# A change to a kernel

A Trainium2 kernel in Tile for eight cores. Each change is traced through the code before it is run; then its result is given, and at the end why.

## The inputs

From the reference program:

~~~python
kernel_name = 'mk_flamingo_gated_d1_seqx_r4_3ae2ac'
~~~

The reference program's inputs, by name, type and shape, before any split over the cores:

~~~text
x: bfloat16 [8, 512, 256]
ctx_1024: bfloat16 [8, 512, 256]
g_xattn: bfloat16 [1]
g_ffn: bfloat16 [1]
L0_xattn_Wq: bfloat16 [256, 256]
L0_xattn_bq: bfloat16 [256]
L0_xattn_Wk: bfloat16 [256, 256]
L0_xattn_bk: bfloat16 [256]
L0_xattn_Wv: bfloat16 [256, 256]
L0_xattn_bv: bfloat16 [256]
L0_xattn_Wo: bfloat16 [256, 256]
L0_xattn_bo: bfloat16 [256]
L0_ffn_clip_x: bfloat16 [1]
L0_ffn_clip_down: bfloat16 [1]
L0_ffn_w_gate: bfloat16 [704, 256]
L0_ffn_w_up: bfloat16 [704, 256]
L0_ffn_w_down: bfloat16 [256, 704]
~~~

## The kernel

This version passes the check below.

~~~python
import contextlib
import ml_dtypes
import numpy as np
import concourse.bass as bass
import concourse.tile as tile
from concourse import mybir
from concourse.libnrt import CoreAddress, get_dma_mask_from_physical, logical_to_physical_core_id
F32 = mybir.dt.float32
BF16 = mybir.dt.bfloat16
F16 = mybir.dt.float16
I8 = mybir.dt.int8
ALU = mybir.AluOpType
ACT = mybir.ActivationFunctionType
AX = mybir.AxisListType
ENG = mybir.EngineType
MAGIC = 12582912.0
C16 = 1536.0
ALL = ("core_a", "core_b", "hbm")
GRP = [list(range(8))]
def input_shard_spec():
    return {"x": (None, ALL, None), "ctx_1024": (None, ALL, None)}
def kernel(tc, ins, outs):
    nc = tc.nc
    out = outs[0]
    x, ctx = ins["x"], ins["ctx_1024"]
    V, S, G, T = nc.vector, nc.scalar, nc.gpsimd, nc.tensor
    cm = np.zeros((128, 132), np.float32)
    p = np.arange(128)
    cm[:, :128] = np.eye(128)
    cm[:, 128] = (p % 32) < 16
    cm[:, 129] = (p % 32) >= 16
    cm[:, 130] = -cm[:, 129]
    cdram = nc.inline_tensor(cm)
    bdram = nc.inline_tensor(np.eye(128).astype(ml_dtypes.bfloat16))
    es = contextlib.ExitStack()
    with es:
        cp = es.enter_context(tc.sbuf_pool(name="const", bufs=1))
        wp = es.enter_context(tc.sbuf_pool(name="work", bufs=1))
        ps = es.enter_context(tc.psum_pool(name="ps", bufs=1))
        psc_ctx = tc.psum_pool(name="psc", bufs=1)
        psc = psc_ctx.__enter__()
        cx = cp.tile([128, 4, 256], BF16, name="cx")
        xt = cp.tile([128, 4, 256], BF16, name="xt")
        identb = cp.tile([128, 128], BF16, name="identb")
        cst = cp.tile([128, 132], F32, name="cst")
        w_sb = {n: cp.tile([128, 2, 256], BF16, name="w" + n) for n in ("Wq", "Wk", "Wv", "Wo")}
        def ld_w(eng, n):
            eng.dma_start(out=w_sb[n][:], in_=ins["L0_xattn_" + n][:, :].rearrange("(c p) n -> p c n", p=128))
        nc.sync.dma_start(out=cx[:], in_=ctx[:, :, :].flatten().rearrange("(t p d) -> p t d", p=128, d=256))
        nc.scalar.dma_start(out=identb[:], in_=bdram[:])
        ld_w(nc.sync, "Wk")
        nc.sync.dma_start(out=xt[:], in_=x[:, :, :].flatten().rearrange("(t p d) -> p t d", p=128, d=256))
        nc.sync.dma_start(out=cst[:], in_=cdram[:])
        ld_w(nc.sync, "Wq")
        ld_w(nc.sync, "Wv")
        wgu = cp.tile([128, 2, 6, 256], BF16, name="wgu")
        wd = cp.tile([128, 2, 704], BF16, name="wd")
        for i, n in enumerate(("L0_ffn_w_gate", "L0_ffn_w_up")):
            nc.sync.dma_start(out=wgu[:, i, 0:5, :], in_=ins[n][0:640, :].rearrange("(c p) d -> p c d", p=128))
            nc.sync.dma_start(out=wgu[0:64, i, 5, :], in_=ins[n][640:704, :])
        nc.sync.dma_start(out=wd[:], in_=ins["L0_ffn_w_down"][:, :].rearrange("(c p) i -> p c i", p=128))
        ld_w(nc.sync, "Wo")
        bq3 = cp.tile([1, 2, 256], BF16, name="bq3")
        nc.scalar.dma_start(out=bq3[:, 1, :], in_=ins["L0_xattn_bk"][:].unsqueeze(0))
        nc.scalar.dma_start(out=bq3[:, 0, :], in_=ins["L0_xattn_bq"][:].unsqueeze(0))
        bo = cp.tile([128, 256], BF16, name="bo")
        bvb = cp.tile([128, 256], BF16, name="bvb")
        sc4 = cp.tile([128, 4], BF16, name="sc4")
        identf = cst[:, :128]
        identh = cp.tile([128, 128], F16, name="identh")
        one1 = cp.tile([1, 128], BF16, name="one1")
        tbf = cp.tile([128, 256], F32, name="tbf")
        tbh = cp.tile([128, 2, 256], F16, name="tbh")
        th512 = cp.tile([128, 1], F32, name="th512")
        ones16 = cp.tile([128, 1], F16, name="ones16")
        negc = cp.tile([128, 1], F32, name="negc")
        mhalf = cp.tile([128, 4], F32, name="mhalf")
        c16 = cp.tile([128, 1], F32, name="c16")
        dummy = cp.tile([128, 1], F32, name="dummy")
        Qbd = wp.tile([128, 4, 8, 4, 64], F16, name="Qbd")
        wkd = cp.tile([128, 2, 16, 2, 16], BF16, name="wkd")
        wqd = cp.tile([128, 2, 16, 2, 16], BF16, name="wqd")
        bqkd = cp.tile([1, 2, 16, 2, 16], BF16, name="bqkd")
        bqkf = cp.tile([128, 2, 4], F32, name="bqkf")
        front = wp.tile([128, 8192], F16, name="front", tag="E3")
        mKA = front[:, 0:1024].rearrange("p (i k q b) -> p i k q b", i=16, k=2, q=4)
        mKB = front[:, 1024:2048].rearrange("p (i k q b) -> p i k q b", i=16, k=2, q=4)
        xnT = front[:, 2048:4096].rearrange("p (a c t) -> p a c t", a=2, c=2)
        mV = front[0:64, 4096:6144].rearrange("p (b d) -> p b d", b=8)
        KA = wp.tile([128, 8, 16, 2, 4, 8], F16, name="KA")
        KB = wp.tile([128, 8, 16, 2, 4, 8], F16, name="KB")
        Vs = wp.tile([128, 4, 8, 256], F16, name="Vs")
        def dup_w(dst, n, eng):
            for d in range(2):
                eng.tensor_copy(out=dst[:, :, :, d, :], in_=w_sb[n][:].rearrange("p c (h d) -> p c h d", d=16))
        with tc.manual_schedule(engines={ENG.PE, ENG.Activation, ENG.DVE, ENG.Pool}):
            wz = cp.tile([128, 512], BF16, name="wz")
            def warm(n, tag="m"):
                pw = (ps if tag == "m" else psc).tile([128, 512], F32, name="pw", tag=tag, bufs=4 if tag == "m" else 2)
                for _ in range(n):
                    T.matmul(pw[:], lhsT=wz[:, 0:128], rhs=wz[:], start=True, stop=True)
            V.memset(wz[:], 0.0)
            G.memset(negc[:], -3.0)
            G.memset(one1[:], 1.0)
            G.memset(ones16[:], 1.0)
            S.activation(out=dummy[:], in_=negc[:], func=ACT.Exp)
            V.memset(Qbd[:, 0:3], 0.0)
            nc.gpsimd.dma_start(out=bvb[:], in_=ins["L0_xattn_bv"][:].partition_broadcast(128))
            for i, n in enumerate(("g_xattn", "g_ffn", "L0_ffn_clip_x", "L0_ffn_clip_down")):
                nc.gpsimd.dma_start(out=sc4[:, i:i + 1], in_=ins[n][:].partition_broadcast(128))
            nc.gpsimd.dma_start(out=bo[:], in_=ins["L0_xattn_bo"][:].partition_broadcast(128))
            G.memset(mhalf[:], -0.5)
            G.memset(Qbd[:, 3], 0.0)
            G.memset(c16[:], C16)
            warm(7)
            cT = wp.tile([128, 2, 512], BF16, name="cT")
            ptc = []
            for dc in range(2):
                pt = ps.tile([128, 512], BF16, name="ptc", tag="m", bufs=4)
                for t in range(4):
                    T.transpose(pt[:, t * 128:(t + 1) * 128], cx[:, t, dc * 128:(dc + 1) * 128], identb[:])
                ptc.append(pt)
            dup_w(wkd, "Wk", V)
            S.copy(out=cT[:, 0], in_=ptc[0][:])
            V.tensor_copy(out=cT[:, 1], in_=ptc[1][:])
            for d in range(2):
                V.tensor_copy(out=bqkd[:, :, :, d, :], in_=bq3[:, 0:2].rearrange("p c (h d) -> p c h d", d=16))
            pb0 = psc.tile([128, 2, 4], F32, name="pb0", tag="sc", bufs=2)
            for i in range(2):
                for qd in range(4):
                    T.matmul(pb0[:, i, qd:qd + 1], lhsT=bqkd[:, i, qd * 4:qd * 4 + 4].rearrange("p a b c -> p (a b c)"), rhs=one1[:, 0:1], start=True, stop=True)
            V.tensor_copy(out=bqkf[:], in_=pb0[:])
            st1 = wp.tile([128, 4, 6], F32, name="st1")
            mv = wp.tile([128, 4, 2], F32, name="mv1")
            ve1 = wp.tile([128, 4], F32, name="ve1")
            rs = wp.tile([128, 4], F32, name="rs1")
            for t in range(4):
                V.bn_stats(out=st1[:, t, :], in_=xt[:, t, :])
            for t in range(4):
                V.bn_aggr(out=mv[:, t, :], in_=st1[:, t, :])
            V.tensor_scalar(out=ve1[:], in0=mv[:, :, 1], scalar1=1e-5, scalar2=None, op0=ALU.add)
            for t in range(4):
                G.tensor_tensor(out=rs[:, t:t + 1], in0=ve1[:, t:t + 1], in1=mhalf[:, t:t + 1], op=ALU.pow)
            bqs = cp.tile([128, 4], F32, name="bqs")
            for qd in range(4):
                pk = ps.tile([128, 8, 2, 2, 16], F32, name="pk", tag="m", bufs=4)
                for dc in range(2):
                    T.matmul(pk[:], lhsT=wkd[:, dc, qd * 4:qd * 4 + 4].rearrange("p a b c -> p (a b c)"), rhs=cT[:, dc, :], start=dc == 0, stop=dc == 1)
                for kp, m_ in enumerate((mKA, mKB)):
                    S.activation(out=m_[:, :, :, qd, :].rearrange("p i k b -> p b k i"), in_=pk[:, :, kp], func=ACT.Identity, bias=bqkf[:, 1, qd:qd + 1])
            V.tensor_scalar(out=bqs[:], in0=bqkf[:, 0, :], scalar1=0.25, scalar2=None, op0=ALU.mult)
            ccm = tc.collective(replica_groups=GRP, shared_outs=[KA[:], KB[:], Vs[:]], sems=3)
            cc = ccm.__enter__()
            flat = "p r i k q b -> p r (i k q b)"
            for K_, m_, sem in ((KA, mKA, cc.sems[0]), (KB, mKB, cc.sems[1])):
                inc = cc.remote_dma_broadcast_einops(K_[:].rearrange(flat), m_.rearrange("p i k q b -> p (i k q b)"), remote_sem=sem, repeat="R p f -> S p R f")
                cc.wait_inc(sem, inc, acquire=[K_[:]])
            xn = wp.tile([128, 4, 256], F32, name="xn")
            for t in range(4):
                V.tensor_scalar(out=xn[:, t, :], in0=xt[:, t, :], scalar1=mv[:, t, 0:1], scalar2=rs[:, t:t + 1],
                                op0=ALU.subtract, op1=ALU.mult)
            dup_w(wqd, "Wq", G)
            warm(3)
            pts = [ps.tile([128, 512], F32, name="pt", tag="m", bufs=4) for dc in range(2)]
            for t in range(4):
                for dc in range(2):
                    T.transpose(pts[dc][:, t * 128:(t + 1) * 128], xn[:, t, dc * 128:(dc + 1) * 128], identf)
            for dc in range(2):
                S.copy(out=xnT[:, 0, dc, :], in_=pts[dc][:])
                V.tensor_tensor(out=xnT[:, 1, dc, :], in0=pts[dc][:], in1=xnT[:, 0, dc, :], op=ALU.subtract)
            warm(2)
            V.tensor_copy(out=identh[:], in_=identf)
            th = cp.tile([128, 4], F32, name="th")
            S.activation(out=th[:, 0:2], in_=sc4[:, 0:2], func=ACT.Tanh)
            S.activation(out=th[:, 2:4], in_=sc4[:, 2:4], func=ACT.Tanh, scale=0.5)
            pqs = []
            for qd in range(4):
                pq = ps.tile([128, 512], F32, name="pq", tag="m", bufs=4)
                n = 0
                for hl in range(2):
                    for dc in range(2):
                        T.matmul(pq[:], lhsT=wqd[:, dc, qd * 4:qd * 4 + 4].rearrange("p a b c -> p (a b c)"), rhs=xnT[:, hl, dc, :], start=n == 0, stop=n == 3)
                        n += 1
                pqs.append(pq)
            def q1(qd):
                qh = front[:, 6144 + 512 * (qd % 2):6656 + 512 * (qd % 2)]
                tq_ = wp.tile([128, 512], F32, name="qt", tag="qf", bufs=2)
                S.activation(out=qh, in_=pqs[qd][:], func=ACT.Identity, scale=0.25, bias=bqs[:, qd:qd + 1])
                G.tensor_scalar(out=tq_[:], in0=qh, scalar1=cst[:, 130:131], scalar2=bqs[:, qd:qd + 1], op0=ALU.mult, op1=ALU.add)
                return tq_
            def q2(qd, tq_):
                qs = front[:, 7168 + 512 * (qd % 2):7680 + 512 * (qd % 2)]
                V.scalar_tensor_tensor(out=qs, in0=pqs[qd][:], scalar=0.25, in1=tq_[:], op0=ALU.mult, op1=ALU.add)
                for hh in range(4):
                    o = Qbd[32 * hh:32 * hh + 32, qd, :, hh, :]
                    i_ = qs[32 * hh:32 * hh + 32, :].rearrange("p (b q) -> p b q", b=8)
                    if hh == 3:
                        S.copy(out=o, in_=i_)
                    else:
                        (G if hh == 2 else V).tensor_copy(out=o, in_=i_)
            t0_ = q1(0)
            t1_ = q1(1)
            q2(0, t0_)
            t0_ = q1(2)
            q2(1, t1_)
            t1_ = q1(3)
            q2(2, t0_)
            q2(3, t1_)
            def vproj(i):
                pv = ps.tile([128, 256], F32, name="pv", tag="m", bufs=4)
                for dc in range(2):
                    T.matmul(pv[:], lhsT=cT[:, dc, i * 128:i * 128 + 128], rhs=w_sb["Wv"][:, dc, :], start=dc == 0, stop=dc == 1)
                for j in range(2):
                    V.tensor_tensor(out=mV[:, 2 * i + j, :], in0=pv[64 * j:64 * j + 64, :], in1=bvb[64 * j:64 * j + 64, :], op=ALU.add)
            def vsend():
                inc = 0
                for kc in range(4):
                    inc += cc.remote_dma_broadcast_einops(Vs[:, kc].rearrange("p b d -> p (b d)"), mV[kc * 16:kc * 16 + 16].rearrange("p b d -> p (b d)"),
                                                          remote_sem=cc.sems[2], repeat="R p f -> S (R p) f")
                cc.wait_inc(cc.sems[2], inc, acquire=[Vs[:]])
                ccm.__exit__(None, None, None)
            par = cp.tile([128, 2], F32, name="par")
            V.tensor_scalar(out=par[:], in0=cst[:, 128:130], scalar1=1.0 / 512, scalar2=None, op0=ALU.mult)
            V.tensor_scalar(out=th512[:], in0=th[:, 0:1], scalar1=512.0, scalar2=None, op0=ALU.mult)
            sg = cp.tile([128, 2], F32, name="sg")
            V.tensor_scalar(out=sg[:], in0=th[:, 2:4], scalar1=1.0, scalar2=0.5 / 127.0, op0=ALU.add, op1=ALU.mult)
            idx_ = cp.tile([128, 128], F32, name="idx_")
            idh_ = cp.tile([128, 128], F32, name="idh_")
            V.tensor_scalar(out=idx_[:], in0=identf, scalar1=sg[:, 0:1], scalar2=-1.0, op0=ALU.mult, op1=ALU.mult)
            V.tensor_scalar(out=idh_[:], in0=identf, scalar1=sg[:, 1:2], scalar2=None, op0=ALU.mult)
            def kview(kc, qd, b):
                return (KA, KB)[kc // 2][:, :, :, kc % 2, qd, b].rearrange("p r i -> p (r i)")
            E = [wp.tile([128, 8, 1024], F16, name=f"E{kc}") for kc in range(4)]
            rr = wp.tile([128, 4, 64], F32, name="rr")
            rb = wp.tile([128, 4, 1, 64], F16, name="rb")
            am = wp.tile([128, 14], F32, name="am")
            ainv = wp.tile([128, 14], F32, name="ainv")
            pS = {}
            def scores(s):
                kc, b = divmod(s, 8)
                pe = psc.tile([128, 1024], F32, name="pe", tag="sc", bufs=2)
                for qd in range(4):
                    if s == 0:
                        warm(4 if qd < 2 else 3)
                    T.matmul(pe[:, qd * 256:(qd + 1) * 256], lhsT=kview(kc, qd, b),
                             rhs=Qbd[:, qd, b].rearrange("p a q -> p (a q)"), start=True, stop=True)
                w = 512 if s == 31 else 1024
                for o in range(0, 1024, w):
                    S.activation(out=E[kc][:, b, o:o + w], in_=pe[:, o:o + w], func=ACT.Exp, bias=negc[:])
            def pre(eng, kc, b):
                pp = wp.tile([128, 1024], F16, name="pp", bufs=2)
                eng.tensor_tensor(out=pp[:], in0=E[kc][:, b], in1=E[kc][:, b + 1], op=ALU.add)
                return pp[:]
            def sums(kc, src, first=False, last=False):
                if first:
                    pS[kc] = ps.tile([128, 64], F32, name="pS", tag="m", bufs=4)
                for g in range(16):
                    T.matmul(pS[kc][:], lhsT=identh[:], rhs=src[:, g * 64:(g + 1) * 64], start=first and g == 0, stop=last and g == 15)
            po2 = {}
            def av(kc, b):
                if b // 2 not in po2:
                    po2[b // 2] = ps.tile([128, 2, 2, 2, 64], F32, name="po", tag="m", bufs=4)
                po = po2[b // 2]
                for half in range(2):
                    for j in range(4):
                        hp = half * 4 + j
                        T.matmul(po[32 * j:32 * j + 32, half, :, b % 2, :], lhsT=Vs[:, kc, b, 32 * hp:32 * hp + 32],
                                 rhs=E[kc][:, b, hp * 128:hp * 128 + 128],
                                 start=kc == 0 and b % 2 == 0 and half == 0,
                                 stop=kc == 3 and b % 2 == 1 and half == 1, tile_position=(0, 32 * j))
            def recips(kc):
                V.reciprocal(out=rr[:, kc], in_=pS[kc][:])
                V.tensor_scalar(out=rb[:, kc, 0, :], in0=rr[:, kc], scalar1=th512[:], scalar2=None, op0=ALU.mult)
            def mult(eng, kc, b):
                ev = E[kc][:, b].rearrange("p (g q) -> p g q", q=64)
                eng.tensor_tensor(out=ev, in0=ev, in1=rb[:, kc].to_broadcast([128, 16, 64]), op=ALU.mult)
            okh = wp.tile([128, 4, 64], F16, name="okh")
            cnt = wp.tile([128, 2], F16, name="cnt")
            okn = wp.tile([1, 1], mybir.dt.int32, name="okn")
            def guard(k0, k1):
                V.tensor_scalar(out=okh[:, k0:k1], in0=rr[:, k0:k1], scalar1=1.0 / 6.0e4, scalar2=None, op0=ALU.is_ge)
                V.scalar_tensor_tensor(out=okh[:, k0:k1], in0=rr[:, k0:k1], scalar=50.0, in1=okh[:, k0:k1], op0=ALU.is_le, op1=ALU.mult,
                                       accum_out=cnt[:, k0 // 3:k0 // 3 + 1])
            def wquant(i, c):
                if i < 2:
                    tq = wp.tile([128, 256], F16, name="tq", bufs=2)
                    src, sc = wgu[:, i, c, :], ainv[:, i * 6 + c:i * 6 + c + 1]
                else:
                    tq = wp.tile([128, 704], F16, name="tq2")
                    src, sc = wd[:, c, :], ainv[:, 12 + c:13 + c]
                G.tensor_scalar(out=tq[:], in0=src, scalar1=sc, scalar2=C16, op0=ALU.mult, op1=ALU.add)
                G.tensor_scalar(out=src, in0=tq[:], scalar1=1.0, scalar2=-C16, op0=ALU.mult, op1=ALU.add)
            def bias_prep():
                G.tensor_scalar(out=tbf[:], in0=bo[:], scalar1=th[:, 0:1], scalar2=0.0, op0=ALU.mult, op1=ALU.add)
                G.tensor_copy(out=tbh[:, 0, :], in_=tbf[:])
                G.tensor_tensor(out=tbh[:, 1, :], in0=tbf[:], in1=tbh[:, 0, :], op=ALU.subtract)
            wjobs = [(i, c) for i in range(2) for c in range(6)] + [(2, 0), (2, 1)]
            pend = {}
            EARLY = {18: (0, 0), 20: (0, 2), 23: (1, 0), 26: (1, 2), 28: (2, 0), 31: (2, 2)}
            G.memset(wgu[64:128, :, 5, :], 0.0)
            for s in range(32):
                kc, b = divmod(s, 8)
                scores(s)
                if s < 4:
                    vproj(s)
                if b in (5, 6):
                    sums(kc, pend[kc, 2 * b - 10], first=b == 5)
                elif kc and b == 0:
                    sums(kc - 1, pend[kc - 1, 4])
                elif kc and b == 1:
                    sums(kc - 1, pend[kc - 1, 6], last=True)
                if s in (0, 5, 12):
                    i0, i1, w_ = {0: (0, 6, wgu[:, 0]), 5: (6, 12, wgu[:, 1]), 12: (12, 14, wd[:])}[s]
                    V.tensor_reduce(out=am[:, i0:i1], in_=w_, axis=AX.X, op=ALU.max, apply_absolute_value=True)
                    V.tensor_scalar(out=am[:, i0:i1], in0=am[:, i0:i1], scalar1=1e-30, scalar2=1.0 / 127.0, op0=ALU.max, op1=ALU.mult)
                    V.reciprocal(out=ainv[:, i0:i1], in_=am[:, i0:i1])
                if kc and b == 0:
                    pend[kc - 1, 6] = pre(V, kc - 1, 6)
                if b == 4:
                    pend[kc, 2] = pre(V, kc, 2)
                if b == 6:
                    pend[kc, 4] = pre(V, kc, 4)
                if kc and b == 2:
                    recips(kc - 1)
                if 10 <= s < 18:
                    mult(V, 0, s - 10)
                elif 18 <= s < 24:
                    mult(V, 1, s - 18)
                elif 26 <= s < 32:
                    mult(V, 2, s - 26)
                if s == 29:
                    guard(0, 3)
                if s in EARLY:
                    kc_, b_ = EARLY[s]
                    av(kc_, b_)
                    av(kc_, b_ + 1)
                if s == 0:
                    bias_prep()
                if s == 4:
                    vsend()
                if b == 2:
                    pend[kc, 0] = pre(G, kc, 0)
                elif s in (19, 21):
                    mult(G, 1, 6 + (s == 21))
                elif s in (27, 29):
                    mult(G, 2, 6 + (s == 29))
                elif wjobs and s >= 3:
                    wquant(*wjobs.pop(0))
            assert not wjobs, wjobs
            wguT = wp.tile([128, 2, 2, 640], BF16, name="wguT")
            wmix = wp.tile([128, 2, 2, 64], BF16, name="wmix")
            wdT = wp.tile([128, 6, 256], BF16, name="wdT")
            def wguT_make(i):
                for dc in range(2):
                    pt = ps1.tile([128, 1024], BF16, name="ptw", tag="s1", bufs=4)
                    for c in range(6):
                        T.transpose(pt[:, c * 128:(c + 1) * 128], wgu[:, i, c, dc * 128:(dc + 1) * 128], identb[:])
                    (V.tensor_copy if dc else S.copy)(out=wguT[:, i, dc], in_=pt[:, 0:640])
                    (V.tensor_copy if dc else S.copy)(out=wmix[:, dc, i], in_=pt[:, 640:704])
            def wdT_make(ic):
                n = 128 if ic < 5 else 64
                pt = ps.tile([128, 256], BF16, name="ptd", tag="m", bufs=4)
                for c in range(2):
                    T.transpose(pt[:n, c * 128:(c + 1) * 128], wd[:, c, ic * 128:ic * 128 + n], identb[:])
                S.copy(out=wdT[:n, ic, :], in_=pt[:n, :])
            sums(3, pend[3, 4])
            sums(3, E[3][:, 6])
            sums(3, E[3][:, 7], last=True)
            recips(3)
            guard(3, 4)
            mult(V, 3, 0)
            mult(G, 3, 2)
            rest = [(kc, b) for b in range(4, 8) for kc in range(3)]
            for a_ in rest:
                av(*a_)
            pf = psc.tile([1, 1], F32, name="pf", tag="sc", bufs=2)
            for i in range(2):
                T.matmul(pf[:], lhsT=cnt[:, i:i + 1], rhs=ones16[:], start=i == 0, stop=i == 1)
            S.copy(out=okn[:], in_=pf[:])
            mult(V, 3, 1)
            NB = 3
            warm(3, "sc")
            OT = wp.tile([128, 2, 4, 2, 128], F16, name="OT")
            O32 = wp.tile([128, 4, 2, 128], F32, name="O32")
            xc = wp.tile([128, 4, 256], F32, name="xc")
            x1 = xc
            xn2 = wp.tile([128, 4, 256], F32, name="xn2", tag="xn")
            mxr = wp.tile([128, 4], F32, name="mxr")
            mx4 = wp.tile([128, 4], F32, name="mx4")
            st2 = wp.tile([128, 4, 6], F32, name="st2")
            mv2 = wp.tile([128, 4, 2], F32, name="mv2")
            ve2 = wp.tile([128, 4], F32, name="ve2")
            rs2 = wp.tile([128, 4], F32, name="rs2")
            py = {}
            px2 = {}
            def exact_softmax():
                mx5 = wp.tile([128, 5, 64], F32, name="mx5", tag="cT")
                mxp = mx5[:, 4]
                sd = xn2
                def rescore(kc, b):
                    pe = psc.tile([128, 1024], F32, name="pe", tag="sc", bufs=2)
                    for qd in range(4):
                        T.matmul(pe[:, qd * 256:(qd + 1) * 256],
                                 lhsT=(KA, KB)[kc // 2][:, :, :, kc % 2, qd, bass.ds(b, 1)].rearrange("p r i o -> p (r i o)"),
                                 rhs=Qbd[:, qd, bass.ds(b, 1)].rearrange("p o a q -> p (o a q)"), start=True, stop=True)
                    return pe
                V.memset(mx5[:], -3.0e38)
                with tc.For_i(0, 16, hint_engines=()) as i_:
                        b = i_ % 8
                        for kc in range(4):
                            pe = rescore(kc, b)
                            V.tensor_reduce(out=mxp, in_=pe[:].rearrange("p (g q) -> p q g", q=64), axis=AX.X, op=ALU.max)
                            V.tensor_tensor(out=mx5[:, kc], in0=mx5[:, kc], in1=mxp, op=ALU.max)
                            V.tensor_tensor(out=sd[:].rearrange("p t (g q) -> p (t g) q", q=64), in0=pe[:].rearrange("p (g q) -> p g q", q=64),
                                            in1=mx5[:, kc].unsqueeze(1).to_broadcast([128, 16, 64]), op=ALU.subtract)
                            S.activation(out=E[kc][:, bass.ds(b, 1)].rearrange("p o f -> p (o f)"), in_=sd[:].rearrange("p t d -> p (t d)"), func=ACT.Exp)
                for kc in range(4):
                    V.tensor_reduce(out=mxp, in_=E[kc][:].rearrange("p b (g q) -> p q b g", q=64), axis=AX.XY, op=ALU.add)
                    V.reciprocal(out=rr[:, kc], in_=mxp)
                    V.tensor_scalar(out=rb[:, kc, 0, :], in0=rr[:, kc], scalar1=th512[:], scalar2=None, op0=ALU.mult)
                    nb = 8 if kc < 3 else NB
                    e_ = E[kc][:, 0:nb].rearrange("p b (g q) -> p (b g) q", q=64)
                    V.tensor_tensor(out=e_, in0=e_, in1=rb[:, kc].to_broadcast([128, nb * 16, 64]), op=ALU.mult)
                osb = KA[:].rearrange("p r i k q b -> p (r i k q b)").bitcast(F32)[:, 0:2048].rearrange("p (b h r q) -> p b h r q", b=8, h=2, r=2)
                with tc.For_i(0, 8, hint_engines=()) as b:
                    pd = psc.tile([128, 2, 512], F32, name="pe", tag="sc", bufs=2)
                    for half in range(2):
                        for kc in range(3):
                            T.matmul(pd[:, half, :], lhsT=Vs[:, kc, bass.ds(b, 1), half * 128:half * 128 + 128].rearrange("p o d -> p (o d)"),
                                     rhs=E[kc][:, bass.ds(b, 1), half * 512:half * 512 + 512].rearrange("p o f -> p (o f)"), start=kc == 0, stop=kc == 2)
                        for j in range(4):
                            V.tensor_copy(out=osb[32 * j:32 * j + 32, bass.ds(b, 1), half].rearrange("p o r q -> p (o r q)"), in_=pd[32 * j:32 * j + 32, half, j * 128:j * 128 + 128])
                for bp in range(4):
                    for half in range(2):
                        V.tensor_copy(out=po2[bp][:, half].rearrange("p r b q -> p b r q"), in_=osb[:, 2 * bp:2 * bp + 2, half])
            flag = nc.values_load(okn[:])
            with tc.If(flag < 128 * 256):
                exact_softmax()
            psc_ctx.__exit__(None, None, None)
            ps1 = es.enter_context(tc.psum_pool(name="ps1", bufs=1, reuse_waits="tile"))
            def o_sel0(bp):
                S.activation(out=O32[:, bp], in_=po2[bp][:, :, 0].rearrange("p h b q -> p h (b q)"), func=ACT.Copy, scale=par[:, 0:1])
            def o_sel1(bp):
                V.scalar_tensor_tensor(out=O32[:, bp], in0=po2[bp][:, :, 1].rearrange("p h b q -> p h (b q)"), scalar=par[:, 1:2],
                                       in1=O32[:, bp], op0=ALU.mult, op1=ALU.add)
            def o_hi(bp):
                S.copy(out=OT[:, 0, bp], in_=O32[:, bp])
            def o_lo(eng, bp):
                eng.tensor_tensor(out=OT[:, 1, bp], in0=O32[:, bp], in1=OT[:, 0, bp], op=ALU.subtract)
            def wo_pre(bp):
                py[bp] = ps1.tile([128, 256], F32, name="py", tag="s1", bufs=4)[:]
                T.matmul(py[bp], lhsT=identb[:], rhs=xt[:, bp, :], start=True, stop=False)
                for hl in range(2):
                    T.matmul(py[bp], lhsT=identh[:], rhs=tbh[:, hl, :], start=False, stop=False)
            def wo(bp, hl):
                for half in range(2):
                    T.matmul(py[bp], lhsT=OT[:, hl, bp, half, :], rhs=w_sb["Wo"][:, half, :], start=False, stop=hl + half == 2)
            def bn(t):
                V.bn_stats(out=st2[:, t, :], in_=py[t])
            def aggr(t):
                V.bn_aggr(out=mv2[:, t, :], in_=st2[:, t, :])
                V.tensor_scalar(out=ve2[:, t:t + 1], in0=mv2[:, t, 1:2], scalar1=1e-5, scalar2=None, op0=ALU.add)
                G.tensor_tensor(out=rs2[:, t:t + 1], in0=ve2[:, t:t + 1], in1=mhalf[:, t:t + 1], op=ALU.pow)
                S.activation(out=xc[:, t, :], in_=py[t], func=ACT.Identity, scale=-1.0, bias=mv2[:, t, 0:1])
            def ln2b(t):
                V.tensor_reduce(out=mxr[:, t:t + 1], in_=xc[:, t, :], axis=AX.X, op=ALU.max, apply_absolute_value=True)
            def ln2c(t):
                G.tensor_scalar(out=xn2[:, t, :], in0=xc[:, t, :], scalar1=rs2[:, t:t + 1], scalar2=0.0, op0=ALU.mult, op1=ALU.add)
                for dc in range(2):
                    if t == 0:
                        px2[dc] = ps.tile([128, 512], F32, name="px2", tag="m", bufs=4)
                    T.transpose(px2[dc][:, t * 128:(t + 1) * 128], xn2[:, t, dc * 128:(dc + 1) * 128], identf)
            def av2(bp):
                av(3, 2 * bp)
                av(3, 2 * bp + 1)
            mult(V, 3, 3)
            mult(V, 3, 4)
            mult(V, 3, 5)
            mult(G, 3, 7)
            av2(0)
            av2(1)
            o_sel0(0)
            o_sel0(1)
            o_sel1(0)
            mult(V, 3, 6)
            wo_pre(0)
            wo_pre(1)
            av2(2)
            o_hi(0)
            o_lo(G, 0)
            o_sel0(2)
            o_sel1(1)
            av2(3)
            o_hi(1)
            o_lo(G, 1)
            o_sel0(3)
            o_sel1(2)
            wo_pre(2)
            wo(0, 0)
            wo_pre(3)
            wo(0, 1)
            o_hi(2)
            o_sel1(3)
            o_lo(V, 2)
            o_hi(3)
            wo(1, 0)
            wo(1, 1)
            bn(0)
            o_lo(V, 3)
            aggr(0)
            wo(2, 0)
            wo(2, 1)
            bn(1)
            aggr(1)
            wo(3, 0)
            wo(3, 1)
            bn(2)
            ln2b(0)
            aggr(2)
            ln2c(0)
            bn(3)
            ln2b(1)
            aggr(3)
            ln2c(1)
            ln2b(2)
            ln2b(3)
            V.scalar_tensor_tensor(out=mx4[:], in0=mxr[:], scalar=1e-30, in1=rs2[:], op0=ALU.max, op1=ALU.mult)
            wguT_make(0)
            def allmax(part, n, nm):
                g8 = wp.tile([128, 8, n], F32, name="g8" + nm)
                with tc.collective(replica_groups=GRP, shared_outs=[g8[:]], sems=1) as cc:
                    (recv,) = cc.sems
                    inc = cc.remote_dma_broadcast_einops(g8[:], part, remote_sem=recv, repeat="R p f -> S p R f")
                    if nm == "x":
                        during_x()
                    cc.wait_inc(recv, inc, acquire=[g8[:]])
                m1 = wp.tile([128, 1], F32, name="m1" + nm)
                V.tensor_reduce(out=m1[:], in_=g8[:].rearrange("p r f -> p (r f)"), axis=AX.X, op=ALU.max)
                pm = ps.tile([128, 128], F32, name="pm" + nm, tag="m", bufs=4)
                T.matmul(pm[:], lhsT=m1[:].to_broadcast([128, 128]), rhs=(idx_ if nm == "x" else idh_)[:], start=True, stop=True)
                m2 = wp.tile([128, 1], F32, name="m2" + nm)
                V.tensor_reduce(out=m2[:], in_=pm[:], axis=AX.X, op=ALU.min if nm == "x" else ALU.max)
                return m2
            def during_x():
                ln2c(2)
                ln2c(3)
                wguT_make(1)
                S.activation(out=dummy[:], in_=negc[:], func=ACT.Silu)
                warm(2)
            sx = allmax(mx4[:], 4, "x")
            for t in range(4):
                G.tensor_scalar(out=xc[:, t, :], in0=xc[:, t, :], scalar1=-1.0, scalar2=mv2[:, t, 0:1], op0=ALU.mult, op1=ALU.add)
            eva = wp.tile([128, 4, 8, 256], BF16, name="eva", tag="KA")
            ev = [eva[:, t] for t in range(4)]
            isx = wp.tile([128, 1], F32, name="isx")
            V.reciprocal(out=isx[:], in_=sx[:])
            xq = [wp.tile([128, 512], F16, name=f"xq{dc}") for dc in range(2)]
            xq8 = wp.tile([128, 2, 512], I8, name="xq8", tag="E0")
            warm(4)
            V.tensor_scalar(out=xq8[:, 0], in0=px2[0][:], scalar1=isx[:], scalar2=None, op0=ALU.mult)
            S.activation(out=xq8[:, 1], in_=px2[1][:], func=ACT.Copy, scale=isx[:])
            for dc in range(2):
                V.tensor_copy(out=xq[dc][:], in_=xq8[:, dc])
            sgu = wp.tile([128, 12], F32, name="sgu")
            V.tensor_scalar(out=sgu[:], in0=am[:, 0:12], scalar1=sx[:], scalar2=-1.0, op0=ALU.mult, op1=ALU.mult)
            h = wp.tile([128, 6, 512], F32, name="h", tag="E1")
            hm = wp.tile([128, 6], F32, name="hm")
            G.memset(hm[:], 1e-30)
            G.memset(h[64:128, 5, :], 0.0)
            swdB = wp.tile([128, 256], F32, name="swdB")
            sl = wp.tile([128, 6, 512], F32, name="sl", tag="E2")
            us = wp.tile([128, 2, 512], F32, name="us", tag="E3")
            def hmax(k):
                m = 128 if k < 5 else 64
                V.tensor_reduce(out=hm[:m, k:k + 1], in_=h[:m, k, :], axis=AX.X, op=ALU.max, apply_absolute_value=True)
            for ic in (5, 0, 1, 2, 3, 4):
                pl, tg = (ps1, "s1") if ic % 2 == 0 else (ps, "m")
                pg = [pl.tile([128, 512], F32, name="pg", tag=tg, bufs=4)[:] for _ in range(2 if ic < 5 else 1)]
                for i in range(len(pg)):
                    for dc in range(2):
                        w_ = wguT[:, i, dc, ic * 128:ic * 128 + 128] if ic < 5 else wmix[:, dc].rearrange("p i c -> p (i c)")
                        T.matmul(pg[i], lhsT=w_, rhs=xq[dc][:], start=dc == 0, stop=dc == 1)
                n = 128 if ic < 5 else 64
                up = pg[1] if ic < 5 else pg[0][64:128]
                S.activation(out=sl[:n, ic], in_=pg[0][:n, :], func=ACT.Silu, scale=sgu[:n, ic:ic + 1])
                if ic in (0, 2):
                    S.activation(out=us[:, ic // 2], in_=up, func=ACT.Copy, scale=sgu[:, 6 + ic:7 + ic])
                    G.tensor_tensor(out=h[:, ic, :], in0=us[:, ic // 2], in1=sl[:, ic], op=ALU.mult)
                else:
                    V.scalar_tensor_tensor(out=h[:n, ic, :], in0=up, scalar=sgu[:n, 6 + ic:7 + ic], in1=sl[:n, ic],
                                           op0=ALU.mult, op1=ALU.mult)
                for k in {5: (5,), 1: (0, 1), 3: (2, 3), 4: (4,)}.get(ic, ()):
                    hmax(k)
            pb = ps.tile([128, 256], F32, name="pb", tag="m", bufs=4)
            for c in range(2):
                T.matmul(pb[:, c * 128:(c + 1) * 128], lhsT=am[:, 12 + c:13 + c].to_broadcast([128, 128]), rhs=identf, start=True, stop=True)
            V.tensor_scalar(out=swdB[:], in0=pb[:], scalar1=th[:, 1:2], scalar2=None, op0=ALU.mult)
            for ic in range(6):
                wdT_make(ic)
            warm(5)
            sh = allmax(hm[:], 6, "h")
            warm(3)
            ish = wp.tile([128, 1], F32, name="ish")
            V.reciprocal(out=ish[:], in_=sh[:])
            mine = [wp.tile([128, 256], BF16, name=f"mine{t}", tag=("tq2", "cT", "xq0", "xq1")[t]) for t in range(4)]
            hqa = wp.tile([128, 4, 6, 128], F16, name="hqa", tag="E2")
            hq8 = wp.tile([128, 4, 6, 128], I8, name="hq8", tag="E3")
            def q8(eng, t, i0=0, i1=6):
                hv = h[:, i0:i1, t * 128:(t + 1) * 128]
                if eng is S:
                    S.activation(out=hq8[:, t, i0:i1], in_=hv, func=ACT.Copy, scale=ish[:])
                else:
                    eng.tensor_scalar(out=hq8[:, t, i0:i1], in0=hv, scalar1=ish[:], scalar2=None, op0=ALU.mult)
            def c8(eng, t, i0=0, i1=6):
                (S.copy if eng is S else eng.tensor_copy)(out=hqa[:, t, i0:i1], in_=hq8[:, t, i0:i1])
            def ffn2(t):
                pds[t] = pd = ps.tile([128, 256], F32, name="pd", tag="m", bufs=4)
                for ic in range(6):
                    n = 128 if ic < 5 else 64
                    T.matmul(pd[:], lhsT=hqa[:n, t, ic, :], rhs=wdT[:n, ic, :], start=ic == 0, stop=ic == 5)
            def fin(t, pd):
                td = wp.tile([128, 256], F32, name="td", bufs=2)
                V.scalar_tensor_tensor(out=td[:], in0=pd[:], scalar=sh[:], in1=swdB[:], op0=ALU.mult, op1=ALU.mult)
                V.tensor_tensor(out=mine[t][:], in0=td[:], in1=x1[:, t, :], op=ALU.add)
            pds = {}
            q8(V, 0, 0, 3)
            q8(S, 0, 3, 6)
            c8(V, 0, 0, 3)
            c8(V, 0, 3, 6)
            ffn2(0)
            q8(S, 1)
            q8(S, 3)
            q8(V, 2)
            c8(G, 1)
            ffn2(1)
            fin(0, pds[0])
            c8(V, 2)
            c8(S, 3)
            ffn2(2)
            fin(1, pds[1])
            ffn2(3)
            fin(2, pds[2])
            fin(3, pds[3])
        with tc.manual_schedule(engines={ENG.Pool}):
            with tc.collective(replica_groups=GRP, shared_outs=[eva[:]], sems=4) as cc:
                for arm in tc.SwitchCoreId([ENG.Pool, ENG.SP, ENG.Activation], n=128):
                    rank = arm.logical % 8
                    phys = [logical_to_physical_core_id(arm.logical - rank + r, arm.node_id_4) for r in range(8)]
                    root = CoreAddress.from_physical(phys[0])
                    if rank:
                        mask = get_dma_mask_from_physical(int(arm) % 128, phys[0])
                        for t in range(4):
                            cc.remote_dma(ev[t][:, rank, :], mine[t][:], remote_sem=cc.sems[t], pid=root.pnc, routing_id=root.rid, dma_engine_mask=mask)
                    if not rank:
                        cc.wait_entry_barrier(synchronizes=[eva[:]])
                        inc = sum(bin(get_dma_mask_from_physical(phys[r], phys[0])).count("1") for r in range(1, 8))
                        for t in range(4):
                            for c in range(2):
                                nc.gpsimd.dma_start(out=out[2 * t + c, 0:64, :], in_=mine[t][64 * c:64 * c + 64, :])
                        for t in range(4):
                            cc.wait_inc(cc.sems[t], inc, acquire=[ev[t]])
                        ov = out[:, :, :].rearrange("(t c) (r q) d -> c t q r d", c=2, r=8)
                        for t in range(4):
                            for c in range(2):
                                eng = nc.sync if c else nc.scalar
                                eng.dma_start(out=ov[c, t][:, 1:8, :], in_=ev[t][64 * c:64 * c + 64, 1:8, :])
~~~

## The check

Each version is built for the chip and then run in the instruction-level simulator with its race detector on. The run must end, and the outputs must be finite and agree with the reference within bounds. A version can fail by a data race, a semaphore race, a deadlock, NaN or inf, wrong values, a read of memory that it has not written, or a refusal by the build. The simulator fills memory that was never written with NaN and refuses most reads of bytes that still belong to an earlier tile. Tile gives a tile its slot at its first write; tiles of one tag take their slots in the order in which the code first writes them, while other ready work may be reordered; a deadlock over slots is found when the kernel is built. The race detector takes semaphore waits and drains, with what follows from them, as order. Queue order serves between TensorE's matmuls and transposes, except in the row-tile case below; on another engine it does not order a compute instruction's write after an earlier compute instruction's read, whatever the distance. It also counts as data races, when nothing orders them, two engines on one PSUM bank and 32-partition quadrant, reads included; two matmuls from different row tiles of one tiling mode into one bank and quadrant; and two Pool instructions in which different Q7 cores both read or both write the same 16 partitions, the cores being counted from each operand's start partition. A wait on an engine's compute instruction covers its earlier compute instructions. Most reads of SBUF or PSUM bytes last written under another tensor's name are refused, padding included.

## Change 1, to the kernel above

~~~diff
--- before.py
+++ after.py
@@ -350,13 +350,12 @@
             wguT = wp.tile([128, 2, 2, 640], BF16, name="wguT")
             wmix = wp.tile([128, 2, 2, 64], BF16, name="wmix")
             wdT = wp.tile([128, 6, 256], BF16, name="wdT")
-            def wguT_make(i):
-                for dc in range(2):
-                    pt = ps1.tile([128, 1024], BF16, name="ptw", tag="s1", bufs=4)
-                    for c in range(6):
-                        T.transpose(pt[:, c * 128:(c + 1) * 128], wgu[:, i, c, dc * 128:(dc + 1) * 128], identb[:])
-                    (V.tensor_copy if dc else S.copy)(out=wguT[:, i, dc], in_=pt[:, 0:640])
-                    (V.tensor_copy if dc else S.copy)(out=wmix[:, dc, i], in_=pt[:, 640:704])
+            def wguT_pe(i, pt, dc):
+                for c in range(6):
+                    T.transpose(pt[:, c * 128:(c + 1) * 128], wgu[:, i, c, dc * 128:(dc + 1) * 128], identb[:])
+            def wguT_cp(cp_, i, pt, dc):
+                cp_(out=wguT[:, i, dc], in_=pt[:, 0:640])
+                cp_(out=wmix[:, dc, i], in_=pt[:, 640:704])
             def wdT_make(ic):
                 n = 128 if ic < 5 else 64
                 pt = ps.tile([128, 256], BF16, name="ptd", tag="m", bufs=4)
@@ -379,7 +378,9 @@
             S.copy(out=okn[:], in_=pf[:])
             mult(V, 3, 1)
             NB = 3
-            warm(3, "sc")
+            pw0 = psc.tile([128, 2, 1024], BF16, name="pw0", tag="sc", bufs=2)
+            for dc in range(2):
+                wguT_pe(0, pw0[:, dc], dc)
             OT = wp.tile([128, 2, 4, 2, 128], F16, name="OT")
             O32 = wp.tile([128, 4, 2, 128], F32, name="O32")
             xc = wp.tile([128, 4, 256], F32, name="xc")
@@ -436,6 +437,8 @@
             flag = nc.values_load(okn[:])
             with tc.If(flag < 128 * 256):
                 exact_softmax()
+            for dc in range(2):
+                wguT_cp(S.copy, 0, pw0[:, dc], dc)
             psc_ctx.__exit__(None, None, None)
             ps1 = es.enter_context(tc.psum_pool(name="ps1", bufs=1, reuse_waits="tile"))
             def o_sel0(bp):
@@ -514,6 +517,10 @@
             aggr(1)
             wo(3, 0)
             wo(3, 1)
+            pw1 = [ps1.tile([128, 1024], BF16, name="ptw", tag="s1", bufs=4) for _ in range(2)]
+            wguT_pe(1, pw1[0], 0)
+            wguT_pe(1, pw1[1], 1)
+            warm(3)
             bn(2)
             ln2b(0)
             aggr(2)
@@ -524,8 +531,9 @@
             ln2c(1)
             ln2b(2)
             ln2b(3)
+            wguT_cp(S.copy, 1, pw1[0], 0)
             V.scalar_tensor_tensor(out=mx4[:], in0=mxr[:], scalar=1e-30, in1=rs2[:], op0=ALU.max, op1=ALU.mult)
-            wguT_make(0)
+            wguT_cp(V.tensor_copy, 1, pw1[1], 1)
             def allmax(part, n, nm):
                 g8 = wp.tile([128, 8, n], F32, name="g8" + nm)
                 with tc.collective(replica_groups=GRP, shared_outs=[g8[:]], sems=1) as cc:
@@ -544,7 +552,6 @@
             def during_x():
                 ln2c(2)
                 ln2c(3)
-                wguT_make(1)
                 S.activation(out=dummy[:], in_=negc[:], func=ACT.Silu)
                 warm(2)
             sx = allmax(mx4[:], 4, "x")
~~~

### Trace

1. The hunks, in order.
 - `wguT_make` splits into `wguT_pe` (six PE transposes) and `wguT_cp` (two copies by a given engine).
 - `warm(3, "sc")` gives way to `pw0`, [128,2,1024] BF16 in `psc`, tag "sc", bufs 2, with 12 transposes of gate weights.
 - After the `If` and before `psc_ctx.__exit__`, `S.copy` moves `pw0` to `wguT[:, 0]` and `wmix[:, :, 0]`.
 - After `wo(3, 1)`, two `ptw` tiles (`ps1`, tag "s1", bufs 4) take the up-weight transposes, and `warm(3)` in tag "m" follows.
 - After `ln2b(3)`, S copies `pw1[0]`; after `mx4`, V copies `pw1[1]`.
 - `wguT_make(0)` and the `wguT_make(1)` in `during_x` go.

2. Size of `pw0`. 2 × 1024 × 2 B = 4096 B per partition, which equals `pe` at 1024 × 4 B, so the "sc" slot stays two banks. `ps` has 4 × 1 bank and `psc` 2 × 2, eight in all, as before. `pw0[:, dc]` starts at 0 or 2048 B, and each half uses 6 × 128 × 2 = 1536 B. Each transpose lies within one bank. No space problem.

3. Are the transpose inputs final? `wgu` is rewritten by `wquant`. Jobs pop from s = 3, skipping s = 10, 18, 26 (`b == 2`) and 19, 21, 27, 29. Steps 3 to 9 take seven jobs, 11 to 17 the other seven, so all twelve gate and up jobs are issued by s = 17. The rows `wgu[64:128, :, 5, :]` come from the `G.memset` before the loop. The transposes are traced after all of these, so Tile records a read after write from Pool to PE. The values match those the old position read.

4. Slot for `pw0`. "sc" order is pe(30), pe(31), `pf`, `pw0`. `pf` gets pe(30)'s slot after its exp; `pw0` gets pe(31)'s after its two exps, both on S and issued long before. `pf` itself waits for `cnt` from `guard(3, 4)` on V, and V precedes that only by `recips(3)`, which needs PE sums already issued. No cycle here.

5. `exact_softmax` with `pw0` alive. Question: `rescore` allocates four `pe` tiles per loop trip from the same tag while `pw0` is read only after the `If`; can the second `pe` demand `pw0`'s slot? Slots come from a free pool at first write, not by a fixed turn. `pf` has been read by `S.copy(out=okn...)`, so its slot is free. Trip one, kc = 0: `pe` takes it, V reduces and subtracts from it, and its last reader is the `ALU.subtract` before the next rescore. kc = 1 takes the same slot after that, and so on to kc = 3; the second loop's `pd` likewise is finished by its eight `tensor_copy` calls within the body. One slot is enough, as no two of these tiles have interleaved uses. Double buffering is lost, which costs time on that branch only.

6. Does the branch overwrite `pw0` or what it feeds? It writes `pe`, `pd`, E, `mx5` (tag cT), `xn2`, `rr`, `rb`, KA's bytes and `po2`; none is `wguT`, `wmix` or `pw0`. Both paths leave `pw0` as PE wrote it.

7. Accumulation state. A 2-byte transpose clears written bits of its own bank. While `pw0` is filled, the open groups are the four `po` tiles in the "m" banks, disjoint from `psc`. `pw1` sits in two "s1" banks whose `py` groups must be closed; step 9 checks that. No partial sum is harmed.

8. The hand-over from `psc` to `ps1`. `py[0]` to `py[3]` fall on the four banks of the old pool. `pw0` now has readers on S, where the removed `pw` had none. The copies are issued before `__exit__`, and `reuse_waits="tile"` makes new tiles wait for old ones at those bytes. S performs the four copies first after the `If`, needing only PE transposes already queued, so PE's `wo_pre(0)` waits for something that can finish. A PE write against an S read in one bank is therefore ordered by that wait. How the option is built is not printed, but its name and earlier use with `pe` and `pf` tiles fit this reading.

9. Slots for `pw1`. Tag "s1" has four slots, all held by `py[0..3]`. Question: do the new tiles block PE on a reader that itself waits for later PE work? At the insertion point the code has issued `bn(0)`, `aggr(0)`, `bn(1)`, `aggr(1)`; the final reads of `py[0]` and `py[1]` are the `S.activation(out=xc[:, t, :], in_=py[t]...)` in those `aggr` calls. They need `mv2` from V and PE's `wo(0..1)`, all earlier. Two slots come free, exactly two are wanted. `py[2]` and `py[3]`, read later by `bn(2)`, `bn(3)` and their `aggr`, are untouched. The `wo` groups of 0 and 1 end with `stop=hl + half == 2`, and they have been read before reuse.

10. Readers of `pw1`. S reads `pw1[0]`, V reads `pw1[1]`: different tiles, hence different banks, so S and V do not collide. V's copy follows `mx4` on V; S's follows `aggr(3)`. Both precede `during_x`. PSUM reads of BF16 by both engines are legal; the outputs are BF16 in SBUF.

11. `warm(3)` in "m". It is first written after the `po` tiles; each `po` is released by `o_sel0` (S) and `o_sel1` (V), issued earlier up to `o_sel1(3)`. `pw` takes one slot, `px2[0]`, `px2[1]` two more, `pm` and the `during_x` `pw` the fourth or a freed one. `px2` stays open until `xq8`, leaving two slots for the rest. `wz` is never rewritten.

12. Later use of "s1". `pg` for ic = 0, 2, 4 takes two tiles each, after `py` and `pw1` are read. For ic = 0 both `py[2]`, `py[3]` and `pw1` are released by code already issued, with no PE dependency ahead.

13. Coverage of weights. `wguT[:, 0]`, `wmix[:, dc, 0]` come from `pw0` for dc = 0, 1; `wguT[:, 1]`, `wmix[:, dc, 1]` from `pw1[0]` and `pw1[1]`. All four (i, dc) pairs are written before the FFN matmuls, with the same slices 0:640 and 640:704. Both tiles are SBUF allocations of their own, so no stale name arises.

14. Weighing. No certain fault was found. The riskiest new access is `pw0` held over the `If` in a two-slot tag; the single-use pattern of `pe = rescore(kc, b)` with its last read before the next one, together with free-pool slots, closes it. Next is PE reuse of its banks by `py`, closed by the tile reuse wait. The forecast is a pass.

Verdict before the run: it passes the check (chance of passing: 81 in 100).

### Result

The version deadlocked.

~~~text
concourse.bass_interp.DeadlockException: Deadlock detected!
Tile pe_1238 (needed by I-1228, BassTileConditionalBlock from kernel.py::438) is waiting for a slot of tag 'sc' of pool 'psc' (bufs=2); only 1 of that tag's slots is held (by pw0_1198), but this control-flow block can't start until as many are free as its body uses.
If the tiles on a line above must be live at the same time, raise bufs= for their tag or give some of them another tag.
Core 0, ins I-1320, InstTensorCopy from kernel.py::357 deadlocked waiting for instruction I-1228, BassTileConditionalBlock from kernel.py::438 to start in instruction I-1320
Core 0, ins I-1321, InstTensorCopy from kernel.py::358 deadlocked waiting for instruction I-1320, InstTensorCopy from kernel.py::357 to start in instruction I-1321
Core 0, ins I-1322, InstTensorCopy from kernel.py::357 deadlocked waiting for instruction I-1321, InstTensorCopy from kernel.py::358 to start in instruction I-1322
Core 0, ins I-1322, InstTensorCopy from kernel.py::357 deadlocked waiting for instruction I-1320, InstTensorCopy from kernel.py::357 to start in instruction I-1322
Core 0, ins I-1323, InstTensorCopy from kernel.py::358 deadlocked waiting for instruction I-1321, InstTensorCopy from kernel.py::358 to start in instruction I-1323
Core 0, ins I-1323, InstTensorCopy from kernel.py::358 deadlocked waiting for instruction I-1320, InstTensorCopy from kernel.py::357 to start in instruction I-1323
Core 0, ins I-1324, BassTilePoolBoundary (release boundary of pool psc) from kernel.py::442 deadlocked waiting for instruction I-1300, InstMatmult from kernel.py::430 to complete in instruction I-1324
Core 0, ins I-1324, BassTilePoolBoundary (release boundary of pool psc) from kernel.py::442 deadlocked waiting for instruction I-1250, InstMatmult from kernel.py::404 to complete in instruction I-1324
Core 0, ins I-1324, BassTilePoolBoundary
~~~

## Trying a fix

The message says that block I-1228, the `with tc.If(...)` at line 438, cannot start until tag 'sc' of `psc` (bufs=2) has as many free slots as its body uses; `pw0_1198` holds one and `pe_1238` still wants one. The body writes `pe` eight times and `pd` once, so both slots are wanted. The change put the `pw0` copies, I-1320 to I-1323 (lines 357 and 358), after the `If`. They wait for I-1228, which waits for the slot that only they release: a cycle. The `psc` boundary I-1324 waits behind body matmuls; there the message is cut. A repair can end `pw0`'s last read before the block. A third two-bank slot would exceed PSUM's eight banks, so the copies move ahead. No `m` tile starts in the body, so the `po2` tiles are safe.

~~~diff
--- before.py
+++ after.py
@@ -435,9 +435,9 @@
                     for half in range(2):
                         V.tensor_copy(out=po2[bp][:, half].rearrange("p r b q -> p b r q"), in_=osb[:, 2 * bp:2 * bp + 2, half])
+            for dc in range(2):
+                wguT_cp(S.copy, 0, pw0[:, dc], dc)
             flag = nc.values_load(okn[:])
             with tc.If(flag < 128 * 256):
                 exact_softmax()
-            for dc in range(2):
-                wguT_cp(S.copy, 0, pw0[:, dc], dc)
             psc_ctx.__exit__(None, None, None)
             ps1 = es.enter_context(tc.psum_pool(name="ps1", bufs=1, reuse_waits="tile"))
~~~

The four copies need only the PE transposes queued before them, and `pf` is read by the `okn` copy, so both `sc` slots are free when the block starts. The branch touches neither `wguT` nor `wmix`, and no space total changes. The remaining risk is a fault hidden so far, chiefly `pw1` taking the slots of `py[0]` and `py[1]`; their last reads precede it and depend on no later PE work. A pass is likely. Chance of passing: 88 in 100.

The patched version passed the check.

The run confirms that moving the four copies ahead of the `If` cures the deadlock for the check; the patched version was not run on a chip. "The body writes `pe` eight times" is false: its traced code calls `rescore` four times, 64 calls over the 16 trips. The early transposes stay; given up is the place of the copies after the branch, so the block now follows them. The `pw1` hunks were not tested alone.

## Why change 1 failed

A conditional block is scheduled as a discrete unit: it cannot start until as many of its tag's slots are free as the tiles that start in its body use, and inside `tc.manual_schedule` no reader traced behind it on a listed engine can free one. The slot rule comes from the message. Before the change, `warm(3, "sc")` wrote a tile with no reader after the `If`, and `pf` was read by `S.copy(out=okn[:], ...)` ahead of it, so both slots could be free.

On a chip. The build stops while the instructions are being ordered, so no program exists and nothing reaches a chip.

The trace in hindsight. Step 5 went wrong at "One slot is enough"; that slots come from a free pool at first write is true, but a conditional block must find the slots for the tiles that start in its body free before it starts. The step reached the right place and raised the right question, then closed it by treating the branch body as ordinary code, where a tile waits for the previous one inside the stream. The printed code showed the hold: a write before the `If`, a read after it, one tag with `bufs=2`, and several tiles of that tag in the body.

Step 8's "S performs the four copies first after the `If`" assumed that the block could start. Step 14 then rested the pass on step 5. In the patched version the slot is released before the block, so the question of step 5 no longer arises.

To carry over. When a change inside `tc.manual_schedule` keeps a pooled tile live from before a `tc.If` to a reader after it on a listed engine, check whether the body allocates tiles of the same tag: the slots those tiles use must be free before the block can start, and that reader cannot free one.
